# A change to a kernel

A Trainium2 kernel in raw Bass. Each change is traced through the code before it is run; then its result is given, and at the end why.

## The inputs

The reference program's inputs, by name, type and shape:

~~~text
L0_attn_x: float32 [1, 4096, 512]
L0_attn_w_qkv: float32 [1536, 512]
L0_attn_w_out: float32 [512, 512]
L0_attn_w_c1: float32 [128, 512]
L0_attn_w_c2: float32 [1, 128]
L0_ffn_w_gate: int8 [512, 2048]
L0_ffn_w_up: int8 [512, 2048]
L0_ffn_w_down: int8 [2048, 512]
L0_ffn_s_gate: float32 [2048]
L0_ffn_s_up: float32 [2048]
L0_ffn_s_down: float32 [512]
~~~

## The kernel

This version passes the check below. Parts that the changes do not touch are left out, as marked.

~~~python
from contextlib import ExitStack
import concourse.bass as bass
from concourse import mybir
F32 = mybir.dt.float32
F16 = mybir.dt.float16
BF16 = mybir.dt.bfloat16
I32 = mybir.dt.int32
ALU = mybir.AluOpType
ACT = mybir.ActivationFunctionType
AX = mybir.AxisListType
P = 128
EMB = 512
HEADS = 16
HEAD_DIM = EMB // HEADS
# ... lines 15 to 19 left out
KC = EMB // P
TILE = 512
NB = TILE // P
HG = 4
NG = HEADS // HG
STEPS = NB * NG
X1_SCALE = 2.0 ** 10
# ... lines 27 to 30 left out
def done(kind, instruction, steps=1):
    instruction.then_inc(kind[0], steps)
def wait(kind, eng, tile, n):
    sem, per_tile = kind
    value = tile * per_tile + (n + 1)
    if isinstance(value, int) and value <= 0:
        return
    eng.wait_ge(sem, value)
def free_view(ap, dims, offset=0):
    return bass.AP(ap.tensor, ap.offset + offset, [list(ap.ap[0])] + [list(d) for d in dims])
def build(nc, x, xT, w_qkvT, w_outT, w_gate, w_up, w_down, s_gate, s_up, s_down, rope, mask_mid, mask_first,
          out):
    I8 = mybir.dt.int8
    w_gate, w_up, w_down = (w.bitcast(I8) for w in (w_gate, w_up, w_down))
    S = x.shape[0]
    NT = S // TILE
    ctx = ExitStack()
    with ctx:
# ... lines 49 to 52 left out
        wqkv = sb("wqkv", [P, KC, 3 * EMB], F32)
        wout = sb("wout", [P, KC, EMB], F32)
        wg = sb("wg", [P, KC, INTER], F16)
        wu = sb("wu", [P, KC, INTER], F16)
        wd = sb("wd", [P, STEPS, EMB], F16)
        mask_tile = sb("mask_tile", [P, P], BF16)
        mask_start = sb("mask_start", [P, P], BF16)
        sdown = sb("sdown", [P, EMB], F32)
# ... lines 61 to 86 left out
        x1 = sb("x1", [P, NB, EMB], F32)
        x1T = sb("x1T", [P, 2, KC, TILE], F16)
        fuse = sb("fuse", [P, STEPS, 2, TILE], F16)
        ffn_tmp = sb("ffn_tmp", [P, 2, TILE], F32)
        y = sb("y", [P, 2, EMB], F32)
# ... lines 92 to 94 left out
        mean_var = sb("mean_var", [P, 4, 2], F32)
        rstd = sb("rstd", [P, 4], F32)
        x_rows = qkT[:, 0:2, :, :].rearrange("p s h c -> p (s h c)").bitcast(F32).rearrange("p (b n) -> p b n", b=NB)
        fuse32 = fuse[:, :, :, :].rearrange("p s a t -> p (s a t)").bitcast(F32)
        ROPE_AT, SPLIT_AT = 8, (4, 12)
        rope_t = [fuse32[:, (ROPE_AT + i) * EMB:(ROPE_AT + i + 1) * EMB] for i in range(4)]
        split_flat = [fuse[:, :, :, :].rearrange("p s a t -> p (s a t)")[:, at * 2 * TILE:at * 2 * TILE + 2 * HEADS * P]
                      for at in SPLIT_AT]
        qk_split = [flat.rearrange("p (z h r d) -> p z h r d", z=2, h=HEADS, r=4) for flat in split_flat]
        x1_split = qkT[:, 2:4, :, :].rearrange("p s h c -> p (s h c)").rearrange("p (b z n) -> p b z n", b=NB, z=2)
        o_rows = v_own[:, :, :, :, :].rearrange("p b h z d -> p (b h z d)").bitcast(F32)\
            .rearrange("p (b n) -> p b n", b=NB)
        def halves(rows):
            return rows.bitcast(F16).rearrange("p (z h c) -> p z h c", z=2, h=HG)
        xT_slots = [halves(xT_sb[:, i, :, :].rearrange("p k t -> p (k t)")) for i in range(NB)]
# ... lines 110 to 115 stand in the diff
        V_BANKS = (4, 6, 5, 7)
        FIRST_QK_BANKS = ((2, 3), (0, 1), (5, 6), (2, 3))
        FIRST_V_BANKS = (7, 0, 1, 3)
        FIRST_PROJ_BANKS = (2, 3, 6, 5)
        DOWN_BANKS = (5, 7)
        def ev(name, per_tile):
            return sem(name), per_tile
        v_done = ev("v_done", NB)
        qk_done = ev("qk_done", NB)
        scores_done = ev("scores_done", STEPS)
        pv_done = ev("pv_done", STEPS)
        gate_done = ev("gate_done", STEPS)
# ... lines 128 to 131 left out
        qk_high = ev("qk_high", 4 * NB)
# ... lines 133 to 136 left out
        x1_high = ev("x1_high", NB)
# ... lines 138 to 141 left out
        qk_low = ev("qk_low", NB)
# ... lines 143 to 155 left out
        proj_read = ev("proj_read", NB)
        ln1_chain = ev("ln1_chain", 3 * NB)
        x1_ready = ev("x1_ready", NB)
        x1_low = ev("x1_low", NB)
        x1_moved = ev("x1_moved", NB)
# ... lines 161 to 171 left out
        passed = sem("passed")
        tables_in = sem("tables_in")
        rows_in = sem("rows_in")
        first_rows_in = sem("first_rows_in")
        y_moved = [sem(f"y_moved{i}") for i in range(2)]
        wout_in, wffn_in, const_in, sdown_in = sem("wout_in"), sem("wffn_in"), sem("const_in"), sem("sdown_in")
# ... lines 178 to 202 left out
        def proj_bank(j, ffn):
            return bank32[j if ffn else FIRST_PROJ_BANKS[j]]
        def split_place(s, ffn):
            return xT_slots[s % 2] if ffn else y_slots[s % 2]
        def probsT_place(s, ffn):
            return (xT_slots[2:] + y_slots)[s % 4] if ffn else x1_slots[s % NB]
        def wait_probsT(eng, a, s, ffn):
            if ffn:
                wait(probsT_in[s % 4], eng, a - 1, 16 * (s // 4 + 1) - 1)
            else:
                eng.wait_ge(first_probsT_in[s % NB], 16 * (s // NB + 1))
# ... lines 214 to 220 stand in the diff
            twice = slice(2, 4) if z == 0 else slice(1, 4, 2)
            exact = free_view(rope_place(j, ffn)[2 * odd], [[HALF, HEADS], [0, 2], [1, HALF]], z * EMB // 2)
            high = free_view(qk_split[j % 2][:, z, 0, 0, part], [[P, HEADS], [0, 2], [1, HALF]])
            return qk_split[j % 2][:, z, :, twice, part], exact, high
        def probs_place(s, ffn):
            if ffn or s % 4 < 2:
                return probs[:, s % 2, :, :]
            return ffn_tmp[:, s % 2, :].rearrange("p (h c) -> p h c", h=HG)
        def bodies(eng, first, body):
            first()
            with eng.Fori(1, NT - 1) as t:
# ... lines 232 to 236 left out
        def _(sp):
            def load_xT(a, j, ffn=True):
                wait(*((pv_done, sp, a - 1, STEPS - 1) if ffn else (v_done, sp, a - 1, NB - 1)))
                src = xT.rearrange("(k p) s -> p k s", p=P)[:, :, bass.ds(a * TILE + j * P, P)]
                sp.dma_start(xT_sb[:, j, :, :], src).then_inc(xT_in[j][0], 16)
            def load_tables(a):
                wait(rope_read, sp, a - 1, NB - 1)
                src = rope[bass.ds(a * TILE, TILE), :].rearrange("(b p) c -> p b c", p=P)
                sp.dma_start(tables[:, :, :, :].rearrange("p b c i -> p b (c i)"), src).then_inc(tables_in, 16)
            def turn_qk(a, j):
                if j == 2 and not (isinstance(a, int) and a == 0):
                    for half in range(2):
                        wait_x1T(sp, a - 1, half)
                        sp.sem_inc(passed, 1)
                if j < 2:
                    wait(x1_moved, sp, a - 1, 2 * j + 1)
                    sp.sem_inc(passed, 1)
                wait(qk_low, sp, a, j)
                sp.sem_inc(passed, 1)
                for z, slot in ((0, j), (1, 2 * NB - 1 - j)):
                    sp.dma_start_transpose(qkT[:, slot, :, :], split_flat[j % 2][:, z * HEADS * P:(z + 1) * HEADS * P])\
                        .then_inc(qkT_in[j][0], 16)
            def cross_v(a, j):
                wait(v_low, sp, a, j)
                for part, b in ((slice(0, WINDOW), j), (slice(WINDOW, P), j + 1)):
                    sp.dma_start(v_cross[part, b, :, :, :].rearrange("p h z d -> p (h z d)"),
                                 v_own[part, j, :, :, :].rearrange("p h z d -> p (h z d)")).then_inc(v_cross_in[j][0], 16)
            def load_rows(a, j):
                if j == 0:
                    wait(scores_done, sp, a, 2 * NG - 1)
                sp.dma_start(x_rows[:, j, :], x[bass.ds(a * TILE + j * P, P), :]).then_inc(rows_in, 16)
            def turn_probs(a, s, ffn):
                wait(pv_done, sp, a, s - 4)
                sp.sem_inc(passed, 1)
                if ffn and s in (2, 3):
                    sp.wait_ge(y_moved[s - 2], ((a - 1) * (NB // 2) + 1) * 16)
                    sp.sem_inc(passed, 1)
                wait(probs_low, sp, a, s)
                sp.sem_inc(passed, 1)
                sp.dma_start_transpose(probsT_place(s, ffn).rearrange("p z h c -> p (z h) c"),
                                       split_place(s, ffn).rearrange("p z h c -> p (z h c)"))\
                    .then_inc(probsT_in[s % 4][0] if ffn else first_probsT_in[s % NB], 16)
            def turn_x1(f, j):
                wait(x1_low, sp, f, j)
                sp.sem_inc(passed, 1)
                sp.dma_start_transpose(x1T[:, :, :, j * P:(j + 1) * P].rearrange("p z k t -> p (z k) t"),
                                       x1_split[:, j, :, :].rearrange("p z n -> p (z n)")).then_inc(x1T_in[j // 2][0], 16)
            w_src = w_qkvT.rearrange("(k p) n -> p k n", p=P)
            load_xT(0, 0)
            for k in range(KC):
                sp.dma_start(wqkv[:, k, 0:EMB], w_src[:, k, 0:EMB]).then_inc(wq_even_in[k], 16)
            sp.dma_start(wqkv[:, :, EMB:2 * EMB], w_src[:, :, EMB:2 * EMB]).then_inc(wq_odd_in, 16)
            for src, dst in ((s_gate, s_raw[:, 0:STEPS]), (s_up, s_raw[:, STEPS:2 * STEPS])):
                sp.dma_start(dst, src).then_inc(const_in, 16)
            for j in range(1, NB):
                load_xT(0, j)
            load_tables(0)
            sp.dma_start(wqkv[:, :, 2 * EMB:], w_src[:, :, 2 * EMB:]).then_inc(wv_in, 16)
            sp.dma_start(next_xT.rearrange("p (k s) -> p k s", k=KC),
# ... lines 296 to 301 stand in the diff
                turn_qk(a, 1)
# ... lines 303 to 313 stand in the diff
                        turn_qk(a, 3)
                    if s == 8:
                        load_tables(a + 1)
            def body(t, attn, ffn, more):
                a, f = t, t - 1
                for j in range(NB):
                    turn_x1(f, j)
                if attn:
                    for j in range(NB):
                        turn_qk(a, j)
                        if 1 <= j < NB - 1:
                            cross_v(a, j - 1)
                    for s in range(STEPS):
                        turn_probs(a, s, ffn)
                        if s < 2:
                            cross_v(a, NB - 2 + s)
                        if 0 <= s - (2 * NG - 2) < NB:
                            load_rows(a, s - (2 * NG - 2))
# ... lines 332 to 335 left out
            bodies(sp, first, body)
        @block.gpsimd
        def _(pool):
# ... lines 339 to 345 left out
            def split_probs(a, s, ffn):
                wait(probs_high, pool, a, s)
                place = split_place(s, ffn)
                done(probs_low, pool.tensor_tensor(place[:, 1, :, :], probs_place(s, ffn), place[:, 0, :, :],
                                                   ALU.subtract))
            def split_fuse(f, s):
                wait(fuse_high, pool, f, s)
                done(fuse_low, pool.tensor_tensor(fuse[:, s, 1, :], ffn_tmp[:, s % 2, :], fuse[:, s, 0, :],
                                                  ALU.subtract))
            def spread_maximum(a):
                wait(xmax_found, pool, a - 1, 0)
# ... lines 357 to 366 stand in the diff
                    last = pool.tensor_tensor(*low_operands(j, i, ffn), ALU.subtract)
                done(qk_low, last)
            def invert_deviation1(a, j):
                i = j % 2
                wait(ln1_chain, pool, a, 3 * j + 2)
                done(rstd1, pool.tensor_tensor(rstd[:, i:i + 1], mean_var[:, i, 1:2], half_power[:, :], ALU.pow))
            def first():
                a, ffn = 0, False
# ... lines 375 to 400 stand in the diff
                    if s:
                        split_fuse(f, s - 1)
                if attn:
                    split_probs(a, STEPS - 1, ffn)
                split_fuse(f, STEPS - 1)
                if attn:
                    for j in range(NB):
                        invert_deviation1(a, j)
                    if more:
                        spread_maximum(a)
                for j in range(NB):
                    i = 2 + j % 2
# ... lines 413 to 419 stand in the diff
            def product(dst, pairs):
                for i, (lhsT, rhs) in enumerate(pairs):
                    last = pe.matmul(dst, lhsT, rhs, start=(i == 0), stop=(i == len(pairs) - 1))
                return last
            def qkv(j, part, dst, parts=range(KC)):
                cols = slice(part * EMB, (part + 1) * EMB)
                for k in parts:
                    last = pe.matmul(dst, xT_sb[:, j, k, :], wqkv[:, k, cols], start=(k == 0), stop=(k == KC - 1))
                return last
            def project_even(a, j, ffn, early=False, parts=range(KC)):
                wait_xT(pe, a, j)
                if parts[0]:
                    pass
                elif early:
                    wait(*((v_low, pe, a - 1, 1) if j == 0 else (proj_read, pe, a - 1, 0)))
                elif ffn:
                    wait(*((proj_read, pe, a - 1, 2 * j + 1) if j < 2 else (rope_read, pe, a, j - 2)))
                elif j == NB - 1:
                    wait(rope_read, pe, a, 0)
                even, _ = qk_banks(j, ffn)
                for k in parts:
                    if j == 0 and not ffn:
                        pe.wait_ge(wq_even_in[k], 16)
                    pe.matmul(even, xT_sb[:, j, k, :], wqkv[:, k, 0:EMB], start=(k == 0), stop=(k == KC - 1))
            def project_odd(a, j, ffn, early=False, parts=range(KC)):
                if parts[0] == 0 and early:
                    wait(*((v_low, pe, a - 1, 2) if j == 0 else (proj_read, pe, a - 1, 1)))
                if j == 0 and not ffn:
                    pe.wait_ge(wq_odd_in, 16)
                last = qkv(j, 1, qk_banks(j, ffn)[1], parts)
                if parts[-1] == KC - 1:
                    done(qk_done, last)
            def project_v(a, j, ffn):
# ... lines 453 to 459 left out
                elif j == 1:
                    wait(proj_read, pe, a - 1, NB - 1)
                done(v_done, qkv(j, 2, v_bank(j, ffn)))
            def scores(a, s, ffn):
                b, g = s // NG, s % NG
# ... lines 465 to 475 left out
                for h in range(HG):
# ... lines 477 to 479 left out
                    for quarter, keys in enumerate((k_first, k_first, k_block, k_block)):
                        rows = slice(quarter * P // 4, (quarter + 1) * P // 4)
                        last = pe.matmul(dst[rows, h * P:(h + 1) * P], qkT[:, b, head, rows], keys,
                                         start=True, stop=True)
                done(scores_done, last)
            def weigh_v(a, s, ffn):
                b, g = s // NG, s % NG
# ... lines 487 to 503 left out
            def inner(w, s, dst, rows=slice(0, TILE)):
                cols = slice(s * P, (s + 1) * P)
                return product(dst[:, rows], [(w[:, k, cols], x1T[:, z, k, rows]) for k in range(KC) for z in range(2)])
            def project_o(a, j, ffn):
# ... lines 508 to 515 left out
                done(proj_done, product(proj_bank(j, ffn), [(o_rows[:, j, k * P:(k + 1) * P], wout[:, k, :]) for k in range(KC)]))
            def down(f, j, attn):
                if j >= 2:
                    wait(down_read, pe, f, j - 2)
                elif attn:
# ... lines 521 to 523 left out
                rows = slice(j * P, (j + 1) * P)
                for s in range(STEPS):
                    if j == 0 and (s == 0 or s >= STEPS - 2):
                        wait(fuse_low, pe, f, STEPS - 3 if s == 0 else s)
                    for z in range(2):
                        last = pe.matmul(bank32[DOWN_BANKS[j % 2]], fuse[:, s, z, rows], wd[:, s, :],
                                         start=(s == 0 and z == 0), stop=(s == STEPS - 1 and z == 1))
                done(down_done, last)
            def first():
                a, ffn = 0, False
                for j in range(2):
                    project_even(a, j, ffn)
                    project_odd(a, j, ffn)
                project_v(a, 0, ffn)
                project_even(a, 2, ffn)
                project_odd(a, 2, ffn)
                scores(a, 0, ffn)
                project_even(a, 3, ffn)
                project_odd(a, 3, ffn)
                scores(a, 1, ffn)
                scores(a, 2, ffn)
                project_v(a, 1, ffn)
                halves = (range(KC // 2), range(KC // 2, KC))
                for s in range(1, STEPS):
                    if s + 2 < STEPS:
                        scores(a, s + 2, ffn)
                    if s >= 3:
                        weigh_v(a, s - 3, ffn)
                    if s == 1:
# ... lines 553 to 566 stand in the diff
                project_o(a, 2, ffn)
                weigh_v(a, STEPS - 2, ffn)
                project_v(a + 1, 0, True)
                weigh_v(a, STEPS - 1, ffn)
                project_odd(a + 1, 1, True, True, halves[1])
                project_o(a, NB - 1, ffn)
            def body(t, attn, ffn, more):
                a, f = t, t - 1
                if attn:
                    for j in range(2, NB):
                        project_even(a, j, ffn)
                        project_odd(a, j, ffn)
# ... lines 579 to 582 left out
                for s in range(STEPS):
                    gate_bank, up_bank = bank32[2 * (s % 2)], bank32[2 * (s % 2) + 1]
                    rows = slice(0, TILE)
                    if s == 0 and not attn:
                        wait(proj_read, pe, f, 1)
                        wait_x1T(pe, f, 0)
                        rows = slice(TILE // 2, TILE)
                        inner(wg, s, gate_bank, slice(0, TILE // 2))
                    if s == 0:
                        pe.wait_ge(wffn_in, 3 * 16)
# ... lines 593 to 596 left out
                    elif attn:
                        wait(rope_read, pe, a, NB - 2 + s)
                    elif s == 1:
                        wait(proj_read, pe, f, 3)
                    done(gate_done, inner(wg, s, gate_bank, rows))
# ... lines 602 to 604 left out
                    if attn:
# ... lines 606 to 614 left out
                if attn:
# ... lines 616 to 621 left out
                for j in range(NB):
                    down(f, j, attn)
                if more:
                    for j in range(2):
                        project_even(a + 1, j, ffn)
                        project_odd(a + 1, j, ffn)
# ... lines 628 to 630 left out
        def _(act):
            def copy(dst, src, scale=1.0):
                return act.activation(dst, src, ACT.Copy, scale=scale)
            def keep_fuse_high(f, s):
                wait(fused, act, f, s)
                done(fuse_high, copy(fuse[:, s, 0, :], ffn_tmp[:, s % 2, :]))
            def gate_tanh(f, s):
# ... lines 638 to 640 left out
                done(tanh_done, act.activation(ffn_tmp[:, s % 2, :], bank32[2 * (s % 2)], ACT.Tanh,
                                                scale=tanh_scale[:, s:s + 1]))
            def split_high(a, j, ffn):
# ... lines 644 to 646 left out
                for i in range(4):
                    z, odd = i // 2, i % 2
                    src = free_view(rope_place(j, ffn)[2 * odd], [[HALF, HEADS], [0, 2], [1, HALF]], z * EMB // 2)
                    twice = slice(0, 2) if z == 0 else slice(0, 4, 2)
                    done(qk_high, copy(qk_split[j % 2][:, z, :, twice, odd * HALF:(odd + 1) * HALF], src))
            def keep_v(a, j, ffn):
                if ffn:
                    wait(proj_done, act, a - 1, j)
                if j == 0 and ffn:
                    wait(scale_chain, act, a - 1, 7)
                    wait_v_cross(act, a - 1, NB - 1)
                    copy(v_cross[WINDOW:P, 0, :, :, :].rearrange("p h z d -> p (h z d)"),
# ... lines 659 to 662 left out
                done(v_high, copy(v_own[:, j, :, 0, :], v_bank(j, ffn).rearrange("p (h d) -> p h d", h=HEADS),
                                  v_scale[:, 1:2]))
            def exponentials(a, s):
                wait(bias_done, act, a, s)
                wait(sum_inverted, act, a, s - 2)
                for h in range(HG):
                    unit = bank32[S_BANKS[s % 3]][:, h * P:(h + 1) * P]
                    last = act.activation(unit, unit, ACT.Exp,
                                          bias=neg_max[:, s % 2, h // 3, h % 3:h % 3 + 1], scale=qk_scale[:, 2:3],
                                          accum_out=row_sum[:, s % 2, h:h + 1])
                done(exp_done, last)
            def keep_probs_high(a, s, ffn):
                if s == 0 and ffn:
                    wait(v_done, act, a, NB - 1)
                if s >= 2:
# ... lines 678 to 686 stand in the diff
                split_high(a, 1, ffn)
                exponentials(a, 0)
                keep_v(a, 0, ffn)
                split_high(a, 2, ffn)
                for s in range(1, STEPS):
                    exponentials(a, s)
                    keep_probs_high(a, s - 1, ffn)
                    if s in (2, 3, 5):
                        keep_v(a, s // 2 + s // 3, ffn)
# ... lines 696 to 707 stand in the diff
                    split_high(a, 1, ffn)
                    keep_v(a, 0, ffn)
                    split_high(a, 2, ffn)
                    keep_v(a, 1, ffn)
                    split_high(a, 3, ffn)
                    keep_v(a, 2, ffn)
                    exponentials(a, 0)
                    keep_v(a, 3, ffn)
                for s in range(STEPS):
                    if attn and s:
                        exponentials(a, s)
                        if s >= 2:
                            keep_probs_high(a, s - 1, ffn)
                    gate_tanh(f, s)
                    if attn and s - 1 in SPLIT_AT:
# ... lines 723 to 728 stand in the diff
                    keep_probs_high(a, STEPS - 1, ffn)
# ... lines 730 to 736 stand in the diff
                    act.dma_start(dst, y[:, j % 2, :]).then_inc(y_moved[j % 2], 16)
                if more:
                    split_high(a + 1, 0, ffn)
            act.dma_start(raw_const[:, 0:P], mask_first).then_inc(y_moved[0], 16)
            act.dma_start(raw_const[:, P:2 * P], mask_mid).then_inc(y_moved[1], 16)
            act.wait_ge(consts_ready, 1)
            copy(warm[:, :], tanh_scale[:, 0:1])
            bodies(act, first, body)
            for i in range(2):
                act.wait_ge(y_moved[i], 16 * (1 + NT * NB // 2))
        @block.vector
        def _(dve):
            def rope_products(a, j, ffn):
                even, odd = qk_banks(j, ffn)
                heads = [[HALF, 2 * HEADS], [1, HALF]]
# ... lines 752 to 761 stand in the diff
                    last = dve.tensor_tensor(free_view(place[i], heads), free_view(src, heads), table(i), ALU.mult)
                done(rope_read, last)
            def rope_sums(a, j, ffn):
                place = rope_place(j, ffn)
                wait(rope_read, dve, a, j)
                dve.tensor_tensor(place[0], place[0], place[1], ALU.subtract)
                done(rope_done, dve.tensor_tensor(place[2], place[2], place[3], ALU.add))
            def split_low(a, j, ffn):
                for i in range(4):
                    wait(qk_high, dve, a, 4 * j + i)
                    last = dve.tensor_tensor(*low_operands(j, i, ffn), ALU.subtract)
                done(qk_low, last)
            def split_v(a, j, ffn):
                wait(v_high, dve, a, j)
                done(v_low, dve.scalar_tensor_tensor(out=v_own[:, j, :, 1, :],
                                                      in0=v_bank(j, ffn).rearrange("p (h d) -> p h d", h=HEADS),
                                                      scalar=v_scale[:, 1:2], in1=v_own[:, j, :, 0, :],
                                                      op0=ALU.mult, op1=ALU.subtract))
            def weights(a, s, ffn):
# ... lines 781 to 786 left out
                done(probs_ready, dve.scalar_tensor_tensor(out=probs_place(s, ffn), in0=units, scalar=2.0 ** PROB_BITS,
                                                            in1=inverse, op0=ALU.mult, op1=ALU.mult))
            def keep_o(a, pair):
                wait(pv_done, dve, a, 2 * pair + 1)
                b, g = pair // 2, 2 * (pair % 2)
                parts = bank32[O_BANK].rearrange("p (q z c) -> p q c z", q=4, z=2)
                done(o_kept, dve.tensor_reduce(o_rows[:, b, g * P:(g + 2) * P].rearrange("p (q c) -> p q c", q=4),
                                               parts, AX.X, ALU.add))
            def maxima(a, s):
                wait(scores_done, dve, a, s)
                dve.memset(wait_taker[:, :], 0.0)
                mask = mask_start if (isinstance(a, int) and a == 0 and s < NG) else mask_tile
                for h in range(HG):
                    unit = bank32[S_BANKS[s % 3]][:, h * P:(h + 1) * P]
                    last = dve.tensor_tensor_reduce(out=unit, in0=unit, in1=mask[:, :], scale=1.0, scalar=MASKED,
                                                    op0=ALU.add, op1=ALU.max, accum_out=row_max[:, s % 2, h // 2, h % 2:h % 2 + 1])
                done(max_done, last)
            def bias(a, s):
                wait(max_done, dve, a, s)
                done(bias_done, dve.tensor_scalar(neg_max[:, s % 2, :, 0:3], row_max[:, s % 2, :, 0:2],
                                                   qk_scale[:, 3:4], None, ALU.mult))
            def swiglu(f, s):
                tmp = ffn_tmp[:, s % 2, :]
                wait(tanh_done, dve, f, s)
                done(gated, dve.scalar_tensor_tensor(out=tmp, in0=tmp, scalar=1.0, in1=bank32[2 * (s % 2)],
                                                      op0=ALU.add, op1=ALU.mult))
                wait(up_done, dve, f, s)
                wait(gated, dve, f, s)
                done(fused, dve.scalar_tensor_tensor(out=tmp, in0=bank32[2 * (s % 2) + 1],
                                                      scalar=fuse_scale[:, s:s + 1], in1=tmp,
                                                      op0=ALU.mult, op1=ALU.mult))
# ... lines 818 to 825 stand in the diff
                dve.memset(wait_taker[:, :], 0.0)
                done(chain, dve.bn_aggr(mean_var[:, i, :], stats[:, i, :]))
                wait(chain, dve, tile, first + 1)
                done(chain, dve.tensor_scalar(mean_var[:, i, 1:2], mean_var[:, i, 1:2], EPS, None, ALU.add))
            def start_x1(a, j, ffn):
                if j == 0 and ffn:
                    dve.wait_ge(rows_in, a * 16 * NB)
                elif j == 0:
# ... lines 834 to 847 stand in the diff
                wait(down_done, dve, f, j)
                dve.wait_ge(y_moved[j % 2], (f * (NB // 2) + (j // 2 + 1)) * 16)
                done(down_read, dve.tensor_tensor(rows_y, bank32[DOWN_BANKS[j % 2]], sdown[:, :], ALU.mult))
                if j == 0:
                    wait(x1_moved, dve, f, NB - 1)
                wait(down_read, dve, f, j)
                done(ln2_chain, dve.tensor_tensor(rows_y, rows_y, x1[:, j, :], ALU.add))
                wait(ln2_chain, dve, f, 4 * j)
                moments(ln2_chain, f, 4 * j + 1, rows_y, i)
            def finish_y(f, j):
                rows_y, i = y[:, j % 2, :], 2 + j % 2
                wait(rstd2, dve, f, j)
                done(y_ready, dve.tensor_scalar(rows_y, rows_y, mean_var[:, i, 0:1], rstd[:, i:i + 1],
                                                 ALU.subtract, ALU.mult))
# ... lines 862 to 866 left out
            def next_scales(a, ffn):
# ... lines 868 to 877 left out
                done(scale_chain, dve.tensor_tensor(new_scale[:, 0:1], wider[:, :], power[:, 1:2], ALU.mult))
                wait(scale_chain, dve, a, 3)
                dve.tensor_scalar(qk_scale[:, 2:3], new_scale[:, 0:1], new_scale[:, 0:1], SCALE, ALU.mult, ALU.mult)
                done(scale_chain, dve.reciprocal(new_scale[:, 1:2], new_scale[:, 0:1]))
                wait(scale_chain, dve, a, 4)
                dve.tensor_scalar(qk_scale[:, 3:4], qk_scale[:, 2:3], -1.0, None, ALU.mult)
                done(scale_chain, dve.tensor_tensor(carry_scale[:, :], qk_scale[:, 0:1], new_scale[:, 1:2], ALU.mult))
                wait(scale_chain, dve, a, 5)
                done(scale_chain, dve.tensor_copy(qk_scale[:, 0:2], new_scale[:, :]))
                done(scale_chain, dve.tensor_tensor(v_scale[:, :], new_scale[:, :], v_ratio[:, :], ALU.mult))
            def start_tables(a):
                dve.wait_ge(tables_in, (a + 1) * 16)
                flat = tables[:, :, :, :].rearrange("p b c i -> p (b c i)")
                done(tables_scaled, dve.tensor_scalar(flat, flat, qk_scale[:, 1:2], None, ALU.mult))
                wait(tables_scaled, dve, a, 0)
            def attention_step(a, s, ffn):
                if ffn and s >= 4 and s % 2 == 0:
                    keep_o(a, s // 2 - 2)
# ... lines 896 to 904 left out
            def carry_keys(a):
                wait(scale_chain, dve, a - 1, 7)
                wait_qkT(dve, a - 1, NB - 1)
                done(k_carried, dve.tensor_scalar(before, qkT[:, NB, :, WINDOW:P], carry_scale[:, :], None, ALU.mult))
# ... lines 909 to 912 left out
            def first():
# ... lines 914 to 918 left out
                split_low(a, 0, ffn)
# ... lines 920 to 926 left out
                rope_sums(a, 2, ffn)
                split_v(a, 0, ffn)
                for s in range(STEPS):
                    if s >= 5 and s % 2:
                        keep_o(a, (s - 5) // 2)
                    attention_step(a, s, ffn)
                    if s in (2, 3, 5):
                        split_v(a, s // 2 + s // 3, ffn)
                    if s == 3:
                        rope_products(a, 3, ffn)
                        rope_sums(a, 3, ffn)
# ... lines 938 to 961 stand in the diff
                    .then_inc(sdown_scaled, 1)
                dve.wait_ge(fuse_inverted, 1)
                dve.tensor_scalar(fuse_scale[:, :], fuse_scale[:, :], fuse_inv[:, :],
                                  0.5 * 2.0 ** -18 / X1_SCALE ** 2, ALU.mult, ALU.mult)
            def body(t, attn, ffn, more):
                a, f = t, t - 1
                if attn:
                    for j in range(NB):
                        if j:
                            rope_products(a, j, ffn)
                            rope_sums(a, j, ffn)
# ... lines 973 to 979 stand in the diff
                    split_v(a, NB - 1, ffn)
                for s in range(STEPS):
                    if s:
                        swiglu(f, s - 1)
                    if attn:
                        attention_step(a, s, ffn)
                swiglu(f, STEPS - 1)
                if attn:
                    keep_o(a, STEPS // 2 - 2)
                    for j in range(NB + 2):
                        if j < NB:
                            start_x1(a, j, ffn)
# ... lines 992 to 1000 stand in the diff
                if more:
                    next_scales(a, ffn)
                for j in range(1, NB):
                    start_y(f, j)
                    finish_y(f, j - 1)
                finish_y(f, NB - 1)
                if more:
                    carry_keys(a + 1)
                    first_rope(a + 1)
            def largest_v_weight():
                dve.wait_ge(wv_in, 16)
                dve.tensor_reduce(largest[:, 3:4], wqkv[:, :, 2 * EMB:], AX.XY, ALU.max,
# ... lines 1013 to 1017 left out
            def first_v_scale():
# ... lines 1019 to 1025 left out
                dve.scalar_tensor_tensor(out=wider[:, :], in0=power[:, 3:4], scalar=0.125, in1=v_ratio[:, 0:1],
                                         op0=ALU.mult, op1=ALU.mult).then_inc(v_setup, 1)
                dve.wait_ge(v_setup, 7)
                dve.reciprocal(v_ratio[:, 1:2], wider[:, :])
                dve.tensor_scalar(v_ratio[:, 0:1], wider[:, :], 2.0 ** -PROB_BITS, None, ALU.mult).then_inc(v_setup, 1)
                dve.wait_ge(v_setup, 8)
                dve.tensor_tensor(v_scale[:, :], qk_scale[:, 0:2], v_ratio[:, :], ALU.mult).then_inc(v_setup, 1)
# ... lines 1033 to 1042 left out
            for k in range(KC):
                dve.wait_ge(wq_even_in[k], 16)
                dve.tensor_reduce(part_max[:, k:k + 1], wqkv[:, k, 0:EMB], AX.X, ALU.max,
                                  apply_absolute_value=True).then_inc(setup, 1)
            dve.wait_ge(wq_odd_in, 16)
            dve.tensor_reduce(part_max[:, KC:KC + 1], wqkv[:, :, EMB:2 * EMB], AX.XY, ALU.max,
# ... lines 1049 to 1062 left out
            dve.tensor_scalar(tanh_scale[:, :], s_raw[:, 0:STEPS], 0.5 / X1_SCALE, None, ALU.mult)
            dve.tensor_tensor(fuse_scale[:, :], s_raw[:, 0:STEPS], s_raw[:, STEPS:2 * STEPS], ALU.mult)\
# ... lines 1065 to 1070 left out
            chained(dve.tensor_scalar(power[:, 1:2], power[:, 1:2], 0.125, None, ALU.mult))
            chained(dve.tensor_tensor(qk_scale[:, 0:1], power[:, 0:1], power[:, 1:2], ALU.mult))
            dve.tensor_scalar(qk_scale[:, 2:3], qk_scale[:, 0:1], qk_scale[:, 0:1], SCALE, ALU.mult, ALU.mult)
            chained(dve.reciprocal(qk_scale[:, 1:2], qk_scale[:, 0:1]))
            dve.tensor_scalar(qk_scale[:, 3:4], qk_scale[:, 2:3], -1.0, None, ALU.mult)
# ... lines 1076 to 1080 left out
def kernel(L0_attn_x, L0_attn_w_qkv, L0_attn_w_out, L0_attn_w_c1, L0_attn_w_c2, L0_ffn_w_gate, L0_ffn_w_up,
# ... lines 1082 to 1088 left out
    q, k, v = w[0:EMB], w[EMB:2 * EMB], w[2 * EMB:3 * EMB]
# ... lines 1090 to 1103 left out
    arrays = {
# ... lines 1105 to 1110 left out
        "w_down": np.ascontiguousarray(L0_ffn_w_down).view(np.int32),
        "s_gate": np.ascontiguousarray(np.asarray(L0_ffn_s_gate).reshape(STEPS, P).T),
        "s_up": np.ascontiguousarray(np.asarray(L0_ffn_s_up).reshape(STEPS, P).T),
        "s_down": np.ascontiguousarray(np.asarray(L0_ffn_s_down).reshape(1, EMB)),
# ... lines 1115 to 1121 left out
    out = nc.dram_tensor("out", (n_rows, EMB), F32, kind="ExternalOutput").ap()
# ... lines 1123 to 1125 left out
~~~

## The check

Each version is built for the chip and then run in the instruction-level simulator with its race detector on. The run must end, and the outputs must be finite and agree with the reference within bounds. A version can fail by a data race, a semaphore race, a deadlock, NaN or inf, wrong values, a read of memory that it has not written, or a refusal by the build. The simulator fills memory that was never written with NaN and refuses most reads of bytes that still belong to an earlier tile.

## Change 1, to the kernel above

~~~diff
--- before.py
+++ after.py
@@ -110,6 +110,10 @@
         y_slots = [halves(y[:, i, :]) for i in range(2)]
         x1_slots = [halves(x1[:, i, :]) for i in range(NB)]
         next_xT = fuse32[:, 0:KC * TILE]
+        rope_other = [fuse32[:, i * EMB:(i + 1) * EMB] for i in range(4)]
+        wd32 = wd[:, :, :].rearrange("p s n -> p (s n)").bitcast(F32)
+        first_x_rows = wd32[:, 0:NB * EMB].rearrange("p (b n) -> p b n", b=NB)
+        first_rope_other = [wd32[:, (NB + i) * EMB:(NB + i + 1) * EMB] for i in range(4)]
         bank = [ctx.enter_context(nc.psum_tensor(f"bank{i}", [P, 512], F32)) for i in range(8)]
         bank32 = [b[:, :] for b in bank]
         S_BANKS, O_BANK = (4, 6, 5), 7
@@ -214,7 +218,11 @@
         def wait_v_cross(eng, a, j):
             wait(v_cross_in[j], eng, a, 31)
         def rope_place(j, ffn):
-            return rope_t if ffn or j != 1 else [x1[:, i, :] for i in range(4)]
+            if j % 2 == 0:
+                return rope_t
+            return rope_other if ffn else first_rope_other
+        def rows_place(ffn):
+            return x_rows if ffn else first_x_rows
         def low_operands(j, i, ffn):
             z, odd = i // 2, i % 2
             part = slice(odd * HALF, (odd + 1) * HALF)
@@ -296,6 +304,7 @@
                          xT.rearrange("(k p) s -> p k s", p=P)[:, :, TILE:2 * TILE]).then_inc(next_xT_in, 16)
             sp.dma_start(sdown[:, :], s_down.to_broadcast([P, EMB])).then_inc(sdown_in, 16)
             sp.dma_start(wout[:, :, :], w_outT.rearrange("(k p) n -> p k n", p=P)).then_inc(wout_in, 16)
+            sp.dma_start(first_x_rows, x[0:TILE, :].rearrange("(b p) n -> p b n", p=P)).then_inc(first_rows_in, 16)
             def first():
                 a = 0
                 turn_qk(a, 0)
@@ -303,11 +312,11 @@
                 cross_v(a, 0)
                 for s in range(STEPS):
                     turn_probs(a, s, False)
-                    if s in (1, 3, 7):
-                        cross_v(a, s.bit_length())
+                    if s in (1, 2, 7):
+                        cross_v(a, s // 2 + 1 - s // 7)
                     if s == 2:
                         turn_qk(a, 2)
-                    if s == 4:
+                    if s == 3:
                         for j in range(NB):
                             load_xT(a + 1, j, False)
                     if s == 5:
@@ -357,10 +366,10 @@
                 pool.sem_inc(passed, 1)
                 done(xmax_spread, pool.partition_all_reduce(power[:, 0:1], largest[:, 0:1], P,
                                                             bass.bass_isa.ReduceOp.absmax))
-            def keep_x1(a, j):
+            def keep_x1(a, j, ffn):
                 wait(x1_ready, pool, a, j)
                 pool.sem_inc(passed, 1)
-                done(x1_moved, pool.tensor_copy(x1[:, j, :], x_rows[:, j, :]))
+                done(x1_moved, pool.tensor_copy(x1[:, j, :], rows_place(ffn)[:, j, :]))
             def split_low(a, j, ffn):
                 for i in range(4):
                     wait(qk_high, pool, a, 4 * j + i)
@@ -375,26 +384,26 @@
                 split_low(a, 1, ffn)
                 for s in range(STEPS):
                     split_probs(a, s, ffn)
-                    if s == 1:
+                    if s == 2:
                         split_low(a, 2, ffn)
-                    if s == 3:
+                    if s == 4:
                         split_low(a, 3, ffn)
-                    if s == 5:
-                        wait(scores_done, pool, a, 2 * NG - 1)
-                        pool.dma_start(x_rows[:, :, :], x[a * TILE:(a + 1) * TILE, :].rearrange("(b p) n -> p b n", p=P))\
-                            .then_inc(first_rows_in, 16)
                     if s in (9, 13):
                         invert_deviation1(a, s // 4 - 2)
                 pool.wait_ge(first_probsT_in[NB - 1], 16 * STEPS // NB)
                 for src, dst in ((w_gate, wg), (w_up, wu)):
                     pool.dma_start(dst[:, :, :], src.rearrange("(k p) n -> p k n", p=P)).then_inc(wffn_in, 16)
-                pool.dma_start(wd[:, :, :], w_down.rearrange("(s p) n -> p s n", p=P)).then_inc(wffn_in, 16)
                 for j in range(2, NB):
                     invert_deviation1(a, j)
                 for j in range(NB):
-                    keep_x1(a, j)
+                    keep_x1(a, j, ffn)
+                wait(x1_low, pool, a, NB - 1)
+                pool.dma_start(wd[:, :, :], w_down.rearrange("(s p) n -> p s n", p=P)).then_inc(wffn_in, 16)
             def body(t, attn, ffn, more):
                 a, f = t, t - 1
+                if attn:
+                    for j in range(NB):
+                        split_low(a, j, ffn)
                 for s in range(STEPS):
                     if attn and s:
                         split_probs(a, s - 1, ffn)
@@ -413,7 +422,7 @@
                     wait(ln2_chain, pool, f, 4 * j + 3)
                     done(rstd2, pool.tensor_tensor(rstd[:, i:i + 1], mean_var[:, i, 1:2], half_power[:, :], ALU.pow))
                     if attn:
-                        keep_x1(a, j)
+                        keep_x1(a, j, ffn)
             bodies(pool, first, body)
         @block.tensor
         def _(pe):
@@ -553,14 +562,14 @@
                         project_v(a, 2, ffn)
                     if s == 4:
                         project_v(a, 3, ffn)
-                    if s in (6, 7):
-                        project_even(a + 1, 0, True, True, halves[s - 6])
+                    if s in (7, 9):
+                        project_even(a + 1, 0, True, True, halves[s // 9])
                     if s in (8, 12):
                         project_o(a, s // 4 - 2, ffn)
-                    if s in (9, 10):
-                        project_odd(a + 1, 0, True, True, halves[s - 9])
-                    if s in (11, 13):
-                        project_even(a + 1, 1, True, True, halves[s // 13])
+                    if s in (10, 11):
+                        project_odd(a + 1, 0, True, True, halves[s - 10])
+                    if s in (13, 14):
+                        project_even(a + 1, 1, True, True, halves[s - 13])
                     if s == 15:
                         project_odd(a + 1, 1, True, True, halves[0])
                 weigh_v(a, STEPS - 3, ffn)
@@ -678,9 +687,9 @@
                     wait_probsT(act, a, s - 2, ffn)
                 wait(probs_ready, act, a, s)
                 done(probs_high, copy(split_place(s, ffn)[:, 0, :, :], probs_place(s, ffn)))
-            def split_x1_high(a, j):
+            def split_x1_high(a, j, ffn):
                 wait(x1_ready, act, a, j)
-                done(x1_high, copy(x1_split[:, j, 0, :], x_rows[:, j, :], X1_SCALE))
+                done(x1_high, copy(x1_split[:, j, 0, :], rows_place(ffn)[:, j, :], X1_SCALE))
             def first():
                 a, ffn = 0, False
                 split_high(a, 0, ffn)
@@ -696,12 +705,12 @@
                     if s == 4:
                         split_high(a, 3, ffn)
                     if s == 12:
-                        split_x1_high(a, 0)
+                        split_x1_high(a, 0, ffn)
                 keep_probs_high(a, STEPS - 1, ffn)
-                split_x1_high(a, 1)
+                split_x1_high(a, 1, ffn)
                 split_high(a + 1, 0, True)
-                split_x1_high(a, 2)
-                split_x1_high(a, 3)
+                split_x1_high(a, 2, ffn)
+                split_x1_high(a, 3, ffn)
             def body(t, attn, ffn, more):
                 a, f = t, t - 1
                 if attn:
@@ -723,6 +732,8 @@
                         wait_qkT(act, a, 2 + SPLIT_AT.index(s - 1))
                     if attn and s == 0:
                         keep_probs_high(a, s, ffn)
+                    if attn and s == 1:
+                        wait(qk_low, act, a, NB - 1)
                     if s:
                         keep_fuse_high(f, s - 1)
                 if attn:
@@ -730,7 +741,7 @@
                 keep_fuse_high(f, STEPS - 1)
                 if attn:
                     for j in range(NB):
-                        split_x1_high(a, j)
+                        split_x1_high(a, j, ffn)
                 for j in range(NB):
                     wait(y_ready, act, f, j)
                     dst = out[bass.ds(f * TILE + j * P, P), :]
@@ -752,10 +763,9 @@
                 def table(i):
                     return free_view(tables[:, j, i, :], [[0, 2 * HEADS], [1, HALF]])
                 wait(qk_done, dve, a, j)
-                last_user = j - 1 if ffn else (None, None, 0, 2)[j]
-                if last_user is not None:
-                    wait(qk_high, dve, a, 4 * last_user + 3)
-                    wait(qk_low, dve, a, last_user)
+                if j >= 2:
+                    wait(qk_high, dve, a, 4 * (j - 2) + 3)
+                    wait(qk_low, dve, a, j - 2)
                 place = rope_place(j, ffn)
                 for i in (0, 3, 1, 2):
                     src = (even, odd, odd, even)[i]
@@ -818,8 +828,9 @@
             def add_x(a, j, ffn):
                 wait(proj_done, dve, a, j)
                 scale = v_scale[:, 0:1] if ffn else first_unscale[:, :]
-                done(proj_read, dve.scalar_tensor_tensor(out=x_rows[:, j, :], in0=proj_bank(j, ffn), scalar=scale,
-                                                          in1=x_rows[:, j, :], op0=ALU.mult, op1=ALU.add))
+                rows = rows_place(ffn)[:, j, :]
+                done(proj_read, dve.scalar_tensor_tensor(out=rows, in0=proj_bank(j, ffn), scalar=scale, in1=rows,
+                                                          op0=ALU.mult, op1=ALU.add))
             def moments(chain, tile, first, rows, i):
                 done(chain, dve.bn_stats(stats[:, i, :], rows))
                 wait(chain, dve, tile, first)
@@ -834,14 +845,15 @@
                     dve.wait_ge(first_rows_in, 16)
                 add_x(a, j, ffn)
                 wait(proj_read, dve, a, j)
-                moments(ln1_chain, a, 3 * j, x_rows[:, j, :], j % 2)
-            def finish_x1(a, j):
+                moments(ln1_chain, a, 3 * j, rows_place(ffn)[:, j, :], j % 2)
+            def finish_x1(a, j, ffn):
                 wait(rstd1, dve, a, j)
-                done(x1_ready, dve.tensor_scalar(x_rows[:, j, :], x_rows[:, j, :], mean_var[:, j % 2, 0:1],
+                rows = rows_place(ffn)[:, j, :]
+                done(x1_ready, dve.tensor_scalar(rows, rows, mean_var[:, j % 2, 0:1],
                                                   rstd[:, j % 2:j % 2 + 1], ALU.subtract, ALU.mult))
-            def split_x1(a, j):
+            def split_x1(a, j, ffn):
                 wait(x1_high, dve, a, j)
-                done(x1_low, dve.scalar_tensor_tensor(out=x1_split[:, j, 1, :], in0=x_rows[:, j, :], scalar=X1_SCALE,
+                done(x1_low, dve.scalar_tensor_tensor(out=x1_split[:, j, 1, :], in0=rows_place(ffn)[:, j, :], scalar=X1_SCALE,
                                                        in1=x1_split[:, j, 0, :], op0=ALU.mult, op1=ALU.subtract))
             def start_y(f, j):
                 rows_y, i = y[:, j % 2, :], 2 + j % 2
@@ -938,24 +950,24 @@
                     if s in (9, 13):
                         start_x1(a, s // 4 - 2, ffn)
                     if s in (11, 15):
-                        finish_x1(a, s // 4 - 2)
+                        finish_x1(a, s // 4 - 2, ffn)
                     if s == 14:
-                        split_x1(a, 0)
+                        split_x1(a, 0, ffn)
                 next_scales(a, ffn)
                 carry_keys(a + 1)
                 keep_o(a, STEPS // 2 - 2)
                 start_tables(a + 1)
                 rope_products(a + 1, 0, True)
-                keep_o(a, STEPS // 2 - 1)
                 rope_sums(a + 1, 0, True)
-                split_x1(a, 1)
+                split_x1(a, 1, ffn)
                 dve.wait_ge(v_setup, V_SETUP_STEPS + 1)
                 start_x1(a, 2, ffn)
-                finish_x1(a, 2)
+                keep_o(a, STEPS // 2 - 1)
+                finish_x1(a, 2, ffn)
                 start_x1(a, 3, ffn)
-                split_x1(a, 2)
-                finish_x1(a, 3)
-                split_x1(a, 3)
+                split_x1(a, 2, ffn)
+                finish_x1(a, 3, ffn)
+                split_x1(a, 3, ffn)
                 dve.reciprocal(fuse_inv[:, :], power[:, 2:3]).then_inc(fuse_inverted, 1)
                 dve.wait_ge(sdown_in, 16)
                 dve.tensor_scalar(sdown[:, :], sdown[:, :], power[:, 2:3], 2.0 ** 18, ALU.mult, ALU.mult)\
@@ -973,7 +985,6 @@
                         if j == NB - 1:
                             maxima(a, 0)
                             bias(a, 0)
-                        split_low(a, j, ffn)
                         if j:
                             split_v(a, j - 1, ffn)
                     weights(a, 0, ffn)
@@ -992,9 +1003,9 @@
                         if j == 1:
                             keep_o(a, STEPS // 2 - 1)
                         if 1 <= j <= NB:
-                            finish_x1(a, j - 1)
+                            finish_x1(a, j - 1, ffn)
                         if j >= 2:
-                            split_x1(a, j - 2)
+                            split_x1(a, j - 2, ffn)
                     if more:
                         tile_maximum(a)
                 start_y(f, 0)
~~~

### Trace

1. Hunks in order.
 - Names: `rope_other` is fuse32 floats 0..2047 (fuse steps 0..3). `first_x_rows` is wd32 floats 0..2047 and `first_rope_other` is wd32 2048..4095.
 - `rope_place` goes by parity; `rows_place` is new.
 - SP: an early load of `first_x_rows`; `cross_v` at s 1, 2, 7; `load_xT` at s 3.
 - Pool: `keep_x1` takes ffn; `split_low` moves to s 2 and 4; the x_rows load goes; the wd load moves to the end behind `x1_low`; the body gains four `split_low`.
 - PE: early projections at s 7/9, 10/11, 13/14.
 - ACT: `rows_place`, and a new `wait(qk_low, act, a, NB - 1)`.
 - DVE: the `rope_products` guard is j-2; `rows_place`; `keep_o(7)` is later; body `split_low` is removed.

2. Extents. wd is 16·512 F16 = 16384 B, or 4096 floats. Rows use 4·512 and the rope buffers 4·512, so they fill it exactly and are disjoint. rope_t is fuse steps 8..11, the split buffers are 4..7 and 12..15, and rope_other is 0..3. No overlap and no new allocation.

3. Who writes `first_x_rows` before `add_x`? SP's DMA increments `first_rows_in` by 16, and DVE still runs `dve.wait_ge(first_rows_in, 16)`. Nothing else is in wd that early, since the wd weight load is now last. Closed.

4. Is the j-2 guard sufficient? In tile 0, j=2 reuses rope_t and waits qk_high value 4 and qk_low value 1, as it did before. j=3 reuses first_rope_other and waits qk_high 8 and qk_low 2. DVE's own `split_low(0)` and Pool's `split_low(1)` supply the two; Pool's j=2 comes only after its j=1. In a middle tile a, j=2 waits qk_high 16a+4 and qk_low 4a+1, and j=3 waits 16a+8 and 4a+2. These name the right readers.

5. j=0 and j=1 now wait on nothing. For j=0 of tile 1, the last reader of rope_t is `split_low(0,2)`. Its qk_low leads to `turn_qk(0,2)`, then block 2 scores, then `maxima` at s 8, all before DVE reaches the tail. In later tiles the fuse bytes were last read by `down`, and DVE has passed `wait(down_done, dve, f, j)` for j=3. For j=1 in the body the same wait covers steps 0..3. At tile 1 those steps held next_xT, whose consumer is in left-out lines; the printed lines show no other-engine reader.

6. Could FFN step 0 overwrite rope_other while Pool reads it? ACT writes `fuse[:, 0, 0, :]` at s=1, after the added wait for qk_low value 4a+4. All four body increments are Pool's, in order. The last rope_other reader, j=3, is therefore finished. Steps 4..7 and 12..15 keep their `wait_qkT`, and steps 8..11 are covered by the same qk_low wait.

7. Does moving `split_low` to Pool cycle? Body Pool waits qk_high(0..3). ACT's `split_high` needs rope_done and earlier transposes; SP's transposes need qk_low, which Pool supplies first thing. DVE j=2 needs qk_low(0). Pool's preceding tail, in its last loop, needs only ln2_chain and x1_ready, which DVE gives without needing the next tile's qk_low. No cycle.

8. SP in the first tile. The cross indices are s=1: 1, s=2: 1+1=2, s=7: 3+1-1=3. At s=2 SP blocks on v_low(0,2), given by DVE after `attention_step(3)`. PE's project_v(2) comes at s=1, ACT's keep_v(2) at s=3 needs probsT(0), already issued, and scores 4 and 5 need no block after block 1. Closed. At s=3 `load_xT` waits v_done(3), produced at PE s=4 after weigh_v(1), whose probsT(1) SP has sent. Closed as well.

9. Pool `split_low(2)` follows split_probs(2); SP issues turn_qk(2) after turn_probs(2), so the orders match. `split_low(3)` follows split_probs(4), before SP's turn_qk(3) at s=5. Scores 8 and 12 are issued at PE s=6 and 10, late enough.

10. PE halves: 7//9=0 and 9//9=1; 10-10, 11-10; 13-13, 14-13. Each accumulation has its start and its stop in order. The wait for proj_read(0,0) at s=13 follows project_o(0) at s=8 and DVE's start_x1 at s=9. `project_odd` at 15 needs proj_read(0,1), given at DVE s=13. Fine.

11. `keep_o(7)` after `start_x1(2)`: PE issues project_o(2) before weigh_v(14), so proj_done(2) does not need o_kept(7). start_x1(3) comes after keep_o(7). No deadlock.

12. x1 used to hold the j=1 rope data; it now holds only probsT until keep_x1, so that hazard shrinks. `turn_qk(1, j<2)` still waits x1_moved.

13. The late wd load: who reads the wd bytes last? The last readers of `first_x_rows` are ACT `split_x1_high`, DVE `split_x1` and Pool `pool.tensor_copy(x1[:, j, :], rows_place(ffn)[:, j, :])`. The DMA is guarded by `wait(x1_low, pool, a, NB - 1)`, value 4. That proves DVE's read of row 3 and, through x1_high, ACT's. The rope readers in floats 2048..4095 finished long before through qk_low and the scores.

14. Does it prove Pool's copy of row 3? x1_low(3) depends on x1_ready(3) and x1_high(3), never on x1_moved(3). Pool issues the copy and then the DMA, with no `wait(x1_moved, pool, a, NB - 1)`. The Trainium skill's GPSIMD page says Pool instructions are not a barrier between the Q7 cores: a core may start the next while others still work. Its DMA page has two cores generate the descriptors. The DMA write of wd steps 6..7 (floats 1536..2047) overlaps Pool's read of row 3. Queue order alone is not completion.

15. Weighing: schedules, counts and rope buffers close. The one open pair is Pool's read of `first_x_rows[:, 3, :]` against the w_down DMA on the same bytes, ordered only by issue on one queue. A detector that accepts Pool issue order would let the version through; one that demands completion reports it. The forecast is a data race, with a pass as the near alternative.

Verdict before the run: it fails with a data race (chance of passing: 48 in 100).

### Result

The version failed with a data race.

~~~text
RaceCondition: Single-core race (core 0)
WRITE(wd) without proper synchronization with prior op READ(wd) which is Pool instruction #44, but this WRITE is only synchronized with Pool instructions through #43. The current op is SDMA packets on SWDGE queue 0 (qPoolDynamic) engines 0,1,2,3,4,5,6,7,8,9,10,11,12,13,14,15 (#2 on engine 0).
Prior Instruction I-682 :  PL TensorCopy out=[dt.float32@x1_set:[[2048, 128], [1, 512]]] in=[dt.float32@wd_set:[[4096, 128], [1, 512]]]  update:S[x1_moved]++1
Current Instruction I-693 :  PL DMACopy wait:S[x1_low]>=4 out=[dt.float16@wd_set:[[8192, 128], [512, 16], [1, 512]]] in=[dt.int8@w_down_set:[[512, 128], [65536, 16], [1, 512]]] queue=qPoolDynamic mode=Copy oob_is_err=True cce_op=AluOpType.bypass single_packet=False ant_dge_precooked=False  update:S[wffn_in]+=16
~~~

## Trying a fix

Step 14 found this. The READ, Pool #44, is a `keep_x1` copy, the WRITE I-693. `S[x1_low]>=4` proves Pool only through #43, likely `invert_deviation1(a, 3)`, so no copied row is proven, not row 3 alone. The DMA also needs `x1_moved` at 4.

~~~diff
--- before.py
+++ after.py
@@ -399,4 +399,6 @@
                     keep_x1(a, j, ffn)
                 wait(x1_low, pool, a, NB - 1)
+                pool.sem_inc(passed, 1)
+                wait(x1_moved, pool, a, NB - 1)
                 pool.dma_start(wd[:, :, :], w_down.rearrange("(s p) n -> p s n", p=P)).then_inc(wffn_in, 16)
             def body(t, attn, ffn, more):
~~~

In tile 0 `x1_moved` reaches 4 only when all four Pool copies have completed, while the kept `x1_low` wait covers ACT and DVE. The copies are issued earlier and need only `x1_ready`, so the new wait closes no cycle. The `passed` increment follows the printed pattern between two waits. The remaining risk is a fault this one hid, most likely in the unguarded `rope_other` writes of the loop body; a pass is likelier. Chance of passing: 82 in 100.

The patched version passed the check.

The run confirms that a wait for `x1_moved` at 4 lets the check pass; the patched version was not run on a chip. It cures the fault, and gives up the overlap of the w_down load with the last Pool copies. Whether the extra `passed` increment is needed was not tested. The forecast's "unguarded `rope_other` writes of the loop body" is too wide: the writes for j=3 wait on `qk_high` and `qk_low` of j=1. No other place to mend shows.

## Why change 1 failed

The deciding rule is that issue order on Pool does not complete an earlier read before a DMA writes. It comes from the message, and the Trainium skill's GPSIMD reference supports it: completion gates what waits on the semaphore. Before the change the rows lay in `x_rows`, inside qkT, and SP's `wait(x1_moved, sp, a - 1, 2 * j + 1)` stood before the transposes that refill it.

The trace in hindsight. The forecast before the first run was right, and by the right cause. Step 14 decided it, though it looked at row 3 alone: `x1_low(3)` proves none of the four copies, and the pair reported is most likely the copy of row 0. The result settles the doubt left in step 15: the checker does not accept Pool issue order before a DMA write.

Step 5 is false in "j=0 and j=1 now wait on nothing": `wait(qk_done, dve, a, j)` still runs for every j; only the qk_high and qk_low waits are absent. Its next_xT part rested on left-out lines. Step 3 is false in "Nothing else is in wd that early": `first_rope_other` is there too, on the other floats, as step 2 says. Step 7's "needs only ln2_chain and x1_ready" does not hold for tile 1, where the preceding tail is that of `first()` and also waits for `x1_low`; DVE gives that before its own body, so no cycle follows. Step 13's claim that the rope readers finished "through qk_low and the scores" also leans on unprinted waits in `scores`; the patched version passed with no further wait for those readers.

To carry over. When a change stages data in a buffer that a later DMA fills, list every reader of it, the issuing engine's own compute reads included. Check that the DMA waits for each compute reader's completion, by that reader's semaphore or by one that can rise only after it, as `x1_low` does for ACT's read through `x1_high`, or, for the issuing engine's own compute reads, that an explicit drain stands before the DMA. A wait on another engine's later result need not imply every reader.
